# A change to a kernel

A Trainium2 kernel in raw Bass. Each change is traced through the code before it is run; then its result is given, and at the end why.

## The inputs

The reference program's inputs, by name, type and shape:

~~~text
x: float32 [128, 64, 256]
adj: float32 [64, 64]
L0_gnn_Wg0: float32 [256, 256]
L0_gnn_bg0: float32 [256]
L0_gnn_Wg1: float32 [256, 256]
L0_gnn_bg1: float32 [256]
L0_gnn_Wih: float32 [4, 1024, 256]
L0_gnn_Whh: float32 [4, 1024, 256]
L0_gnn_bih: float32 [4, 1024]
L0_gnn_bhh: float32 [4, 1024]
L1_gnn_W1: float32 [256, 512]
L1_gnn_W2: float32 [512, 1024]
L1_gnn_W3: float32 [1024, 256]
L2_gnn_W1: float32 [256, 128]
L2_gnn_b1: float32 [128]
L2_gnn_W2: float32 [128, 256]
L2_gnn_b2: float32 [256]
L3_gnn_W_lin: float32 [256, 256]
L3_gnn_W_val: float32 [256, 256]
L3_gnn_a: float32 [4, 64]
L3_gnn_W_out: float32 [256, 256]
L3_gnn_src: int32 [512]
L3_gnn_dst: int32 [512]
~~~

## The kernel

This version passes the check below. Parts that the changes do not touch are left out, as marked.

~~~python
from contextlib import ExitStack
import concourse.bass as bass
from concourse import mybir
ALU = mybir.AluOpType
ACT = mybir.ActivationFunctionType
F32 = mybir.dt.float32
BF16 = mybir.dt.bfloat16
I32 = mybir.dt.int32
AX_X = mybir.AxisListType.X
BATCH, T, D = 128, 64, 256
P = 128
GB = 16
NGRP = BATCH // GB
GT = GB * T
TILES = GT // P
HALF = TILES // 2
HN = HALF * P
EDGES = 512
HEADS = 4
# ... lines 20 to 24 left out
def prepare(nc, dram, keep):
    N = T
    with ExitStack() as ctx:
        def sb(name, shape, dt=F32):
            return ctx.enter_context(nc.sbuf_tensor(name, shape, dt))
        def sem(name):
            return ctx.enter_context(nc.semaphore(name))
        ps = ctx.enter_context(nc.psum_tensor("ps_prep", [P, 8, 512], F32))
# ... lines 33 to 38 left out
        ident = keep["ident"]
        ones = sb("ones", [N, P])
# ... lines 41 to 84 left out
        made = sem("consts_made")
# ... lines 86 to 101 left out
        def _(sp):
            for half in range(2):
                rows = slice(half * N, half * N + N)
# ... lines 105 to 145 left out
        def _(dve):
            done = [0]
            def link(ins):
                done[0] += 1
                ins.then_inc(link_s, 1)
                dve.wait_ge(link_s, done[0])
# ... lines 152 to 193 left out
            link(v.tensor_tensor(w["bias"][:, :], w["bias"][:, :], w["bih"][:, :], ALU.add))
# ... lines 195 to 198 left out
            STEP = 24
            with dve.Fori(0, steps_k) as k:
                base = dve.snap(k * STEP)
# ... lines 202 to 274 left out
            PER = CHAIN + 8
            with dve.Fori(0, PASSES) as it:
                base = dve.snap(it * PER)
# ... lines 278 to 413 left out
            bdu, bdut = keep["bd_U"], keep["bd_UT"]
            link(v.memset(bdu[:, :], 0.0))
            link(v.memset(bdut[:, :], 0.0))
            for half in range(2):
                r = slice(half * N, half * N + N)
                link(v.tensor_copy(bdu[r, r], ps[r, 6, 0:N]))
                link(v.tensor_copy(bdut[r, r], ps[r, 6, N:2 * N]))
def col(ap):
# ... lines 422 to 441 stand in the diff
    for p in range(2, MAX_SKIP + 1):
        units += [(p, 0, step, fc) for step in range(p) for fc in range(2)]
    return units
UNITS = lstm_units()
FIRST_UNIT = {p: min(u for u, x in enumerate(UNITS) if x[0] == p) for p in range(1, MAX_SKIP + 1)}
def gates_of(step):
    return (0, 2, 3) if step == 0 else (0, 2, 1, 3)
def f_count(u):
    return sum(1 for x in UNITS[:u] if x[2] > 0)
def windows(buf, kc, p, tile, step):
    if p == 1:
        return buf[:, kc, tile * 512:(tile + 1) * 512]
# ... lines 454 to 460 left out
def layers_0_1(nc, dram, keep):
    with ExitStack() as ctx:
        def sb(name, shape, dt=F32):
            return ctx.enter_context(nc.sbuf_tensor(name, shape, dt))
        def sem(name):
            return ctx.enter_context(nc.semaphore(name))
        w = keep["w"]
        ps = ctx.enter_context(nc.psum_tensor("ps_a", [P, 8, 512], F32))
        X = sb("a_x", [P, TILES, D])
        XR = sb("a_xr", [P, TILES, D])
        AXT = sb("a_axt", [P, 2, GT])
        Y = sb("a_y", [P, TILES, D])
        arena = sb("a_arena", [P, 16384])
        H1T = arena[:, 0:2048].rearrange("p (c n) -> p c n", c=2)
        HT = arena[:, 2048:4096].rearrange("p (c n) -> p c n", c=2)
        HB = arena[:, 4096:6144].rearrange("p (c n) -> p c n", c=2)
# ... lines 477 to 483 left out
        stats = sb("a_stats", [P, HALF, 6])
        mv = sb("a_mv", [P, HALF, 2])
        var = sb("a_var", [P, HALF])
        rstd = sb("a_rstd", [P, HALF])
        mhalf = sb("a_mhalf", [P, HALF])
        ident, bda, bdw = keep["ident"], keep["bd_adjT"], keep["bd_wT"]
        x_in = sem("x_loaded")
# ... lines 491 to 501 left out
        x1_sb = sem("x1_sb")
# ... lines 503 to 507 left out
        x2_ps, x2_sb = sem("x2_ps"), sem("x2_sb")
        var_ready, rstd_ready = sem("var_ready"), sem("rstd_ready")
        stored = sem("x2_stored")
        dve_passed = sem("a_dve_passed")
        own = sem("dve_own")
# ... lines 513 to 515 left out
        LN_CALLS = 4
        block = ctx.enter_context(nc.Block())
        @block.sync
        def _(sp):
            src = dram["x"].rearrange("(g t p) d -> g p t d", p=P, t=TILES)
            dst = dram["x2"].rearrange("(g t p) d -> g p t d", p=P, t=TILES)
# ... lines 522 to 538 left out
        def _(pe):
            mm = nc.tensor.matmul
# ... lines 541 to 547 left out
            with pe.Fori(0, NGRP) as i:
# ... lines 549 to 573 left out
                for u, (p, tile, step, fc) in enumerate(UNITS):
# ... lines 575 to 578 left out
                    src = HT if p == 1 else HB
# ... lines 580 to 646 left out
        def _(act):
            a = nc.scalar.activation
            keep["weights_wait"](act)
            with act.Fori(0, NGRP) as i:
# ... lines 651 to 677 left out
                for h in range(2):
                    act.wait_ge(s1_ps, i * 2 + (h + 1))
                    a(S1[:, 4 * h:4 * h + 4, :], ps[:, 4 * h:4 * h + 4, :], ACT.Relu).then_inc(s1_sb, 1)
                for h in range(2):
                    act.wait_ge(ws_ps, i * 2 + (h + 1))
                    a(WS[:, h, 0:2, :], ps[:, 4 * h:4 * h + 2, :], ACT.Copy).then_inc(ws_act, 1)
                for h in range(2):
                    for oc in range(0, 8, 2):
                        act.wait_ge(s2_ps, i * 16 + (8 * h + oc + 1))
                        a(S2[:, h, oc, :], ps[:, 4 * h + oc % 4, :], ACT.Relu).then_inc(s2_act, 1)
                for h in range(2):
                    act.wait_ge(y3_ps, i * 2 + (h + 1))
                    a(Y[:, 4 * h:4 * h + 4, :], ps[:, 4 * h:4 * h + 2, :], ACT.Copy).then_inc(y3_sb, 1)
        @block.vector
        def _(dve):
            v = nc.vector
            keep["weights_wait"](dve)
            per = keep["dve_links_a"]
            v.memset(var[:, :], 0.0).then_inc(x2_sb, 2)
# ... lines 697 to 703 stand in the diff
                    dve.wait_ge(own, turn + n_own[0])
                for h in range(2):
                    dve.wait_ge(y_ps, i * 2 + (h + 1))
                    v.tensor_tensor(Y[:, 4 * h:4 * h + 4, :],
                                    ps[:, 4 * h:4 * h + 2, :].rearrange("p b (t n) -> p (b t) n", n=D),
                                    across(w["bg1"], HALF), ALU.add).then_inc(y_sb, 1)
                for u, (p, tile, step, fc) in enumerate(UNITS):
# ... lines 711 to 714 left out
                    if step == 0:
# ... lines 716 to 722 left out
                    if last_step:
                        out = windows(HB, fc, p, tile, step)
                        if step > 0 and fc == 0:
                            dve.wait_ge(xpart, i * NF + (f_count(u) + 2))
                    else:
                        out = cells(HS[:, step % 2, fc, :], p)
                    dve.wait_ge(tc_sb, i * NU + (u + 1))
                    v.tensor_tensor(out, cells(g[3], p), cells(g[2], p), ALU.mult).then_inc(h_sb, 1)
                for h in range(2):
                    dve.wait_ge(ht_ps, i * 2 + (h + 1))
                    if h == 0:
                        keep["wait_stored"](dve, stored, i)
                    ins = v.tensor_tensor(XR[:, 4 * h:4 * h + 4, :], X[:, 4 * h:4 * h + 4, :],
# ... lines 736 to 743 stand in the diff
                for h in range(2):
                    for oc in range(1, 8, 2):
                        dve.wait_ge(s2_ps, i * 16 + (8 * h + oc + 1))
                        v.tensor_scalar(S2[:, h, oc, :], ps[:, 4 * h + oc % 4, :], 0.0, None, ALU.max)\
                            .then_inc(s2_dve, 1)
                for h in range(2):
                    dve.wait_ge(x2_ps, i * 2 + (h + 1))
# ... lines 751 to 758 stand in the diff
def layers_2_3(nc, dram, keep):
# ... lines 760 to 765 stand in the diff
        def sem(name):
            return ctx.enter_context(nc.semaphore(name))
        ps = ctx.enter_context(nc.psum_tensor("ps_b", [P, 8, 512], F32))
        ident, bdu, bdut = keep["ident"], keep["bd_U"], keep["bd_UT"]
        W1 = sb("b_W1", [P, 2, 128])
        b1 = sb("b_b1", [P, 1])
        W2 = sb("b_W2", [P, D])
# ... lines 773 to 779 stand in the diff
        src_f = sb("b_src_f", [P, EDGES])
        dst_f = sb("b_dst_f", [P, EDGES])
        ecol_i = sb("b_ecol_i", [P, 2, CH], I32)
        ecol = sb("b_ecol", [P, 2, CH])
        node_i = sb("b_node_i", [P, 1], I32)
        node = sb("b_node", [P, 1])
        col_i = sb("b_col_i", [P, P], I32)
        colm = sb("b_colm", [P, P])
        SRC = sb("b_src1h", [P, EDGES])
        DST = sb("b_dst1h", [P, EDGES])
# ... lines 790 to 813 stand in the diff
        PRO = sb("b_pro", [P, 2, CH, 8, N])
        PT = sb("b_pt", [P, 2, HEADS, N])
        YT = sb("b_yt", [P, 2, GT])
        stats = sb("b_stats", [P, HALF, 6])
        mv = sb("b_mv", [P, HALF, 2])
        var = sb("b_var", [P, HALF])
        rstd = sb("b_rstd", [P, HALF])
        mhalf = sb("b_mhalf", [P, HALF])
        w_in = sem("b_weights")
        const = sem("b_const")
        prep = sem("b_prep")
        aa_in, aa_ps, z_in, z_ps, loga_sb = sem("aa_in"), sem("aa_ps"), sem("z_in"), sem("z_ps"), sem("loga_sb")
        x_in = sem("b_x_loaded")
        ux_ps, ux_sb = sem("ux_ps"), sem("ux_sb")
        hid_ps, hid_sb = sem("hid_ps"), sem("hid_sb")
        o2_ps, o2_sb = sem("o2_ps"), sem("o2_sb")
        x3_ps, x3_sb = sem("x3_ps"), sem("x3_sb")
# ... lines 831 to 837 stand in the diff
                                                       sem("rg_ps"), sem("at_sb"))
        pro_sb, pt_ps, pt_sb, yt_ps, yt_sb = sem("pro_sb"), sem("pt_ps"), sem("pt_sb"), sem("yt_ps"), sem("yt_sb")
        fin_ps, fin_sb = sem("fin_ps"), sem("fin_sb")
        var_ready, rstd_ready = sem("b_var_ready"), sem("b_rstd_ready")
        stored = sem("out_stored")
        dve_passed, pe_passed = sem("b_dve_passed"), sem("b_pe_passed")
        own = sem("b_dve_own")
        LN_CALLS = 4
        block = ctx.enter_context(nc.Block())
        @block.sync
# ... lines 848 to 854 stand in the diff
                    .then_inc(w_in, 16)
            for q, name in enumerate(("src", "dst")):
                sp.dma_start(ecol_i[:, q, :], dram[name + "_col"]).then_inc(w_in, 16)
            sp.dma_start(adjT[:, :], dram["adjT"]).then_inc(w_in, 16)
            sp.dma_start(W1[:, :, :], dram["L2_W1"].rearrange("(c p) n -> p c n", p=P)).then_inc(w_in, 16)
            sp.dma_start(b1[:, :], dram["L2_b1"].rearrange("(p o) -> p o", o=1)).then_inc(w_in, 16)
            sp.dma_start(W2[:, :], dram["L2_W2"]).then_inc(w_in, 16)
            sp.dma_start(b2[:, :], dram["L2_b2"].rearrange("(o d) -> o d", o=1).to_broadcast([P, D])).then_inc(w_in, 16)
            for q, name in enumerate(("W_linT", "W_valT")):
                sp.dma_start(Wlv[:, :, q * D:(q + 1) * D], dram[name].rearrange("(c p) n -> p c n", p=P))\
                    .then_inc(w_in, 16)
            sp.dma_start(Wout[:, :, :], dram["W_outT"].rearrange("(c p) n -> p c n", p=P)).then_inc(w_in, 16)
# ... lines 867 to 882 stand in the diff
            g.memset(mhalf[:, :], -0.5).then_inc(const, 1)
            g.memset(ones[:, :], 1.0).then_inc(const, 1)
            g.memset(eps[:, :], 1e-8).then_inc(const, 1)
            g.memset(APAD[:, :, :], 0.0).then_inc(const, 1)
            g.iota(node_i[:, :], pattern=[[0, 1]], base=0, channel_multiplier=1).then_inc(const, 1)
            g.iota(col_i[:, :], pattern=[[0, 2], [1, N]], base=0, channel_multiplier=0).then_inc(const, 1)
            pool.wait_ge(const, 6)
            with pool.Fori(0, NGRP * LN_CALLS) as n:
                pool.wait_ge(var_ready, n + 1)
                g.tensor_tensor(rstd[:, :], var[:, :], mhalf[:, :], ALU.pow).then_inc(rstd_ready, 1)
        @block.tensor
        def _(pe):
            mm = nc.tensor.matmul
# ... lines 896 to 1068 stand in the diff
            done = [0]
            def made(ins):
                done[0] += 1
                ins.then_inc(prep, 1)
                dve.wait_ge(prep, done[0])
            dve.wait_ge(const, 6)
# ... lines 1075 to 1081 stand in the diff
            made(v.tensor_copy(ecol[:, :, :], ecol_i[:, :, :]))
# ... lines 1083 to 1149 stand in the diff
                            SRCT[:, c, :].rearrange("p (o n) -> p o n", o=1).to_broadcast([P, 8, N]),
# ... lines 1151 to 1164 stand in the diff
    dram = dict(x=x, adj=adj, adjT=adjT, L2_W1=L2_W1, L2_b1=L2_b1, L2_W2=L2_W2, L2_b2=L2_b2, W_linT=W_linT,
                W_valT=W_valT, W_outT=W_outT, a=a, src=src, dst=dst, src_col=src_col,
                dst_col=dst_col, out=out)
    dram["x2"] = nc.dram_tensor("x2_scratch", (BATCH * T, D), F32).ap()
    with ExitStack() as ctx:
        keep = {n: ctx.enter_context(nc.sbuf_tensor(n, [P, P], F32))
                for n in ("ident", "bd_adjT", "bd_wT", "bd_U", "bd_UT")}
        weights_in = ctx.enter_context(nc.semaphore("weights_in"))
        stored_credit = 0
        def wait_stored(eng, stored, i):
            eng.wait_ge(stored, i * 16 + 16)
        keep["wait_stored"] = wait_stored
        with ExitStack() as ctx_w:
            def sb(name, shape):
                return ctx_w.enter_context(nc.sbuf_tensor(name, shape, F32))
# ... lines 1180 to 1186 left out
            loads = [(w["bg0"][:, :], bg0.rearrange("(o d) -> o d", o=1)),
# ... lines 1188 to 1191 left out
                     (w["W1"][:, :, :], L1_W1.rearrange(by_rows, p=P)),
# ... lines 1193 to 1196 left out
            def load_weights(sp):
                for d, s in loads:
                    sp.dma_start(d, s).then_inc(weights_in, 16)
            keep["load_weights"] = load_weights
            keep["weights_wait"] = lambda eng: eng.wait_ge(weights_in, 16 * len(loads))
            keep["dve_links_a"] = LINKS_A
            prepare(nc, dram, keep)
            layers_0_1(nc, dram, keep)
# ... lines 1205 to 1211 stand in the diff
    import concourse.bacc as _bacc
    from concourse import mybir as _mybir
    from concourse.bass_utils import run_bass_kernel_spmd as _run
    i = {k: _np.asarray(v) for k, v in inputs.items()}
    def by_chunk(b):
        return b.reshape(MAX_SKIP, 8, P).transpose(2, 0, 1).reshape(P, MAX_SKIP * 8)
    laid = dict(
        x=i["x"].reshape(BATCH * T, D), adj=i["adj"], adjT=i["adj"].T, Wg0=i["L0_gnn_Wg0"], bg0=i["L0_gnn_bg0"],
# ... lines 1220 to 1224 left out
        dst=i["L3_gnn_dst"], src_col=i["L3_gnn_src"].reshape(-1, P).T, dst_col=i["L3_gnn_dst"].reshape(-1, P).T)
# ... lines 1226 to 1235 left out
~~~

## The check

Each version is built for the chip and then run in the instruction-level simulator with its race detector on. The run must end, and the outputs must be finite and agree with the reference within bounds. A version can fail by a data race, a semaphore race, a deadlock, NaN or inf, wrong values, a read of memory that it has not written, or a refusal by the build. The simulator fills memory that was never written with NaN and refuses most reads of bytes that still belong to an earlier tile. The race detector takes semaphore waits and drains, with what follows from them, as order. Queue order serves between TensorE's matmuls and transposes, except in the row-tile case below; on another engine it does not order a compute instruction's write after an earlier compute instruction's read, whatever the distance. It also counts as data races, when nothing orders them, two engines on one PSUM bank and 32-partition quadrant, reads included; two matmuls from different row tiles of one tiling mode into one bank and quadrant; and two Pool instructions in which different Q7 cores both read or both write the same 16 partitions, the cores being counted from each operand's start partition. A wait on an engine's compute instruction covers its earlier compute instructions. Most reads of SBUF or PSUM bytes last written under another tensor's name are refused, padding included.

## Change 1, to the kernel above

~~~diff
--- before.py
+++ after.py
@@ -422,20 +422,25 @@
     return ap.rearrange("p (n o) -> p n o", o=1)
 def settle(eng, passed):
     eng.sem_inc(passed, 1)
-def layer_norm(nc, eng, link, ln, half, src, dst, turn, stats, mv, var, rstd, var_ready, rstd_ready, passed):
+FIRST = (0, 0)
+def at(turn, per, n):
+    j, k = turn
+    return add(j * (2 * per), k * per + n)
+def add(base, n):
+    return base + n
+def layer_norm(nc, eng, link, ln_value, rows, stats, mv, var, rstd, var_ready, rstd_ready, passed):
     v = nc.vector
     for t in range(HALF):
-        ins = v.bn_stats(stats[:, t, :], src[:, t, :])
+        ins = v.bn_stats(stats[:, t, :], rows[:, t, :])
     link(ins)
     settle(eng, passed)
     for t in range(HALF):
         ins = v.bn_aggr(mv[:, t, :], stats[:, t, :])
     link(ins)
     v.tensor_scalar(var[:, :], mv[:, :, 1], LN_EPS, None, ALU.add).then_inc(var_ready, 1)
-    eng.wait_ge(rstd_ready, turn * ln[1] + (ln[0] + 1))
-    ln[0] += 1
+    eng.wait_ge(rstd_ready, ln_value[0] + 1)
     for t in range(HALF):
-        ins = v.tensor_scalar(dst[:, t, :], src[:, t, :], mv[:, t, 0:1], rstd[:, t:t + 1], ALU.subtract, ALU.mult)
+        ins = v.tensor_scalar(rows[:, t, :], rows[:, t, :], mv[:, t, 0:1], rstd[:, t:t + 1], ALU.subtract, ALU.mult)
     return ins
 def lstm_units():
     units = [(1, tile, 0, fc) for tile in range(2) for fc in range(2)]
@@ -697,7 +702,6 @@
             with dve.Fori(0, NGRP) as i:
                 turn = dve.snap(i * per)
                 n_own = [0]
-                ln = [0, LN_CALLS]
                 def link(ins):
                     n_own[0] += 1
                     ins.then_inc(own, 1)
@@ -736,8 +740,8 @@
                                           ps[:, 4 * h:4 * h + 2, :].rearrange("p b (t n) -> p (b t) n", n=D),
                                           ALU.add)
                     link(ins)
-                    layer_norm(nc, dve, link, ln, h, XR[:, 4 * h:4 * h + 4, :], XR[:, 4 * h:4 * h + 4, :], i, stats,
-                               mv, var, rstd, var_ready, rstd_ready, dve_passed).then_inc(x1_sb, 1)
+                    layer_norm(nc, dve, link, [i * LN_CALLS + (0 + h)], XR[:, 4 * h:4 * h + 4, :], stats, mv, var,
+                               rstd, var_ready, rstd_ready, dve_passed).then_inc(x1_sb, 1)
                 for h in range(2):
                     dve.wait_ge(ws_ps, i * 2 + (h + 1))
                     v.tensor_copy(WS[:, h, 2:4, :], ps[:, 4 * h + 2:4 * h + 4, :]).then_inc(ws_dve, 1)
@@ -751,8 +755,8 @@
                     link(v.tensor_tensor(XR[:, 4 * h:4 * h + 4, :], XR[:, 4 * h:4 * h + 4, :],
                                          ps[:, 4 * h + 2:4 * h + 4, :].rearrange("p b (t n) -> p (b t) n", n=D),
                                          ALU.add))
-                    layer_norm(nc, dve, link, ln, h, XR[:, 4 * h:4 * h + 4, :], XR[:, 4 * h:4 * h + 4, :], i, stats,
-                               mv, var, rstd, var_ready, rstd_ready, dve_passed).then_inc(x2_sb, 1)
+                    layer_norm(nc, dve, link, [i * LN_CALLS + (2 + h)], XR[:, 4 * h:4 * h + 4, :], stats, mv, var,
+                               rstd, var_ready, rstd_ready, dve_passed).then_inc(x2_sb, 1)
                 assert n_own[0] == per, n_own[0]
 def across(row, n):
     return row[:, :].rearrange("p (o d) -> p o d", o=1).to_broadcast([P, n, D])
@@ -760,6 +764,7 @@
     N = T
     CH = EDGES // P
     ROWS = GB * HEADS
+    NH = N // 2
     with ExitStack() as ctx:
         def sb(name, shape, dt=F32):
             return ctx.enter_context(nc.sbuf_tensor(name, shape, dt))
@@ -773,7 +778,7 @@
         b2 = sb("b_b2", [P, D])
         Wlv = sb("b_Wlv", [P, 2, 2 * D])
         Wout = sb("b_Wout", [P, 2, D])
-        APAD = sb("b_apad", [P, 2, 2 * ROWS - HEADS])
+        APAD = sb("b_apad", [P, 2, ROWS - HEADS + P])
         adjT = sb("b_adjT", [N, N])
         src_i = sb("b_src_i", [P, EDGES], I32)
         dst_i = sb("b_dst_i", [P, EDGES], I32)
@@ -790,24 +795,26 @@
         GS = sb("b_gs", [P, EDGES])
         SRCT = sb("b_srcT", [P, CH, N])
         DSTT = sb("b_dstT", [P, CH, P])
-        NEG = sb("b_neg", [ROWS, N, EDGES], BF16)
-        LOGA = sb("b_loga", [ROWS, EDGES])
-        ones = sb("b_ones", [N, ROWS])
-        eps = sb("b_eps", [ROWS, 1])
+        SRClo = SRC[0:NH, :]
+        SRChi = sb("b_src1h_hi", [NH, EDGES])
+        NEG = sb("b_neg", [P, NH, EDGES], BF16)
+        LOGA = sb("b_loga", [P, EDGES])
+        ones = sb("b_ones", [N, P])
+        eps = sb("b_eps", [P, 1])
         X = sb("b_x", [P, TILES, D])
-        XR = sb("b_xr", [P, TILES, D])
+        XR2 = sb("b_xr", [P, 2, TILES, D])
         FT = sb("b_ft", [P, 2, GT])
         HT = sb("b_ht", [P, GT])
         Y = sb("b_y", [P, TILES, D])
-        QV = sb("b_qv", [P, TILES, 2 * D])
+        QV2 = sb("b_qv", [P, 2, TILES, 2 * D])
         ABS = sb("b_abs", [P, 2, EDGES])
         LR = sb("b_lrelu", [P, 2, 2, EDGES])
-        ES = sb("b_es", [ROWS, EDGES])
+        ES = sb("b_es", [P, EDGES])
         EX = sb("b_ex", [ROWS, EDGES])
         JUNK = 8
-        mjunk = sb("b_mjunk", [ROWS, JUNK, EDGES], BF16)
-        m = sb("b_m", [ROWS, N])
-        mT = sb("b_mT", [N, ROWS])
+        mjunk = sb("b_mjunk", [P, JUNK, EDGES], BF16)
+        m = sb("b_m", [P, NH])
+        mT = sb("b_mT", [NH, P])
         EXT = sb("b_ext", [P, CH, ROWS])
         RD = sb("b_rd", [N, ROWS])
         AT = sb("b_at", [P, CH, ROWS])
@@ -831,7 +838,7 @@
         xt_ps, xt_sb = sem("xt_ps"), sem("xt_sb")
         qv_ps, qv_sb = sem("qv_ps"), sem("qv_sb")
         pair_ps, abs_sb, lr_sb = sem("pair_ps"), sem("abs_sb"), sem("lr_sb")
-        score_ps = sem("score_ps")
+        score_ps, es_sb = sem("score_ps"), sem("es_sb")
         m_sb, mT_ps, mT_sb, mg_ps, d_sb, ex_sb = (sem("m_sb"), sem("mT_ps"), sem("mT_sb"), sem("mg_ps"), sem("d_sb"),
                                                   sem("ex_sb"))
         ext_ps, ext_sb, den_ps, rd_sb, rg_ps, at_sb = (sem("ext_ps"), sem("ext_sb"), sem("den_ps"), sem("rd_sb"),
@@ -848,7 +855,7 @@
         def _(sp):
             src = dram["x2"].rearrange("(g t p) d -> g p t d", p=P, t=TILES)
             dst = dram["out"].rearrange("(g t p) d -> g p t d", p=P, t=TILES)
-            sp.sem_inc(stored, 16)
+            sp.sem_inc(stored, 32)
             two = [(src_i, "src"), (dst_i, "dst")]
             for tile, name in two:
                 sp.dma_start(tile[:, :], dram[name].rearrange("(o e) -> o e", o=1).to_broadcast([P, EDGES]))\
@@ -867,16 +874,20 @@
             sp.wait_ge(const, 6)
             for head in range(HEADS):
                 c, s = head // 2, head % 2
-                sp.dma_start(APAD[s * N:(s + 1) * N, c, ROWS - HEADS + head:ROWS - HEADS + head + 1],
-                             dram["a"][head, :].rearrange("(f o) -> f o", o=1)).then_inc(w_in, 16)
+                for at in (ROWS - HEADS + head, 2 * ROWS - HEADS + head):
+                    sp.dma_start(APAD[s * N:(s + 1) * N, c, at:at + 1],
+                                 dram["a"][head, :].rearrange("(f o) -> f o", o=1)).then_inc(w_in, 16)
             sp.dma_start(X[:, :, :], src[0]).then_inc(x_in, 16)
             for g in range(NGRP):
                 if g + 1 < NGRP:
                     sp.wait_ge(x3_sb, 2 * (g + 1))
                     sp.dma_start(X[:, :, :], src[g + 1]).then_inc(x_in, 16)
-                sp.wait_ge(fin_sb, 2 * (g + 2))
-                sp.dma_start(dst[g], XR[:, :, :]).then_inc(stored, 16)
-            sp.wait_ge(stored, 16 * (NGRP + 1))
+                if g >= 1:
+                    sp.wait_ge(fin_sb, 2 * (g + 1))
+                    sp.dma_start(dst[g - 1], XR2[:, (g - 1) % 2, :, :]).then_inc(stored, 16)
+            sp.wait_ge(fin_sb, 2 * (NGRP + 1))
+            sp.dma_start(dst[NGRP - 1], XR2[:, (NGRP - 1) % 2, :, :]).then_inc(stored, 16)
+            sp.wait_ge(stored, 16 * (NGRP + 2))
         @block.gpsimd
         def _(pool):
             g = nc.gpsimd
@@ -896,173 +907,214 @@
             pe.wait_ge(aa_in, 1)
             mm(ps[0:N, 0, :], adjT[:, :], DST[0:N, :], start=True, stop=True).then_inc(aa_ps, 1)
             pe.wait_ge(z_in, 1)
-            mm(ps[0:ROWS, 1, :], ones[:, :], ES[0:N, :], start=True, stop=True).then_inc(z_ps, 1)
+            mm(ps[:, 1, :], ones[:, :], ES[0:N, :], start=True, stop=True).then_inc(z_ps, 1)
             pe.wait_ge(loga_sb, 1)
-            with pe.Fori(0, NGRP) as i:
-                pe.wait_ge(x_in, i * 16 + 16)
-                for h in range(2):
-                    if h == 1:
-                        pe.wait_ge(fin_sb, i * 2 + 2)
+            def spectral(turn, h, step):
+                if step == 0:
+                    pe.wait_ge(x_in, at(turn, 16, 16))
+                    if h == 0:
+                        pe.wait_ge(fin_sb, at(turn, 2, 0))
+                    else:
+                        pe.wait_ge(x3_sb, at(turn, 2, 1))
                     for c in range(2):
                         for t in range(HALF):
-                            last = mm(ps[:, 4 * h + c, t * P:(t + 1) * P], X[:, 4 * h + t, c * P:(c + 1) * P],
+                            last = mm(ps[:, 5 + c, t * P:(t + 1) * P], X[:, 4 * h + t, c * P:(c + 1) * P],
                                       bdu[:, :], start=True, stop=True)
                     last.then_inc(ux_ps, 1)
-                for h in range(2):
-                    pe.wait_ge(ux_sb, i * 2 + (h + 1))
+                elif step == 1:
+                    pe.wait_ge(ux_sb, at(turn, 2, h + 1))
                     for kc in range(2):
-                        last = mm(ps[:, 4 * h + 2, :], W1[:, kc, :], FT[:, kc, h * HN:(h + 1) * HN],
+                        last = mm(ps[:, 7, :], W1[:, kc, :], FT[:, kc, h * HN:(h + 1) * HN],
                                   start=(kc == 0), stop=(kc == 1))
                     last.then_inc(hid_ps, 1)
-                for h in range(2):
-                    pe.wait_ge(hid_sb, i * 2 + (h + 1))
+                elif step == 2:
+                    pe.wait_ge(hid_sb, at(turn, 2, h + 1))
                     for t in range(HALF):
-                        last = mm(ps[:, 4 * h + t // 2, (t % 2) * D:(t % 2 + 1) * D],
+                        last = mm(ps[:, 5 + t // 2, (t % 2) * D:(t % 2 + 1) * D],
                                   HT[:, (4 * h + t) * P:(4 * h + t + 1) * P], W2[:, :], start=True, stop=True)
                     last.then_inc(o2_ps, 1)
-                for h in range(2):
-                    pe.wait_ge(o2_sb, i * 2 + (h + 1))
+                else:
+                    pe.wait_ge(o2_sb, at(turn, 2, h + 1))
                     for u in range(2):
-                        last = mm(ps[:, 4 * h + 2 + u, :], bdut[:, :], Y[:, 4 * h + 2 * u:4 * h + 2 * u + 2, :],
+                        last = mm(ps[:, 5 + u, :], bdut[:, :], Y[:, 4 * h + 2 * u:4 * h + 2 * u + 2, :],
                                   start=True, stop=True)
                     last.then_inc(x3_ps, 1)
-                for h in range(2):
-                    pe.wait_ge(x3_sb, i * 2 + (h + 1))
+            def queries(turn, par):
+                for h in range(2):
+                    pe.wait_ge(x3_sb, at(turn, 2, h + 1))
                     for c in range(2):
                         for t in range(HALF):
-                            last = nc.tensor.transpose(ps[:, 4 * h + c, t * P:(t + 1) * P],
-                                                       XR[:, 4 * h + t, c * P:(c + 1) * P], ident[:, :])
+                            last = nc.tensor.transpose(ps[:, 2 * h + c, t * P:(t + 1) * P],
+                                                       XR2[:, par, 4 * h + t, c * P:(c + 1) * P], ident[:, :])
                     last.then_inc(xt_ps, 1)
-                for h in range(2):
-                    pe.wait_ge(xt_sb, i * 2 + (h + 1))
+                pe.wait_ge(es_sb, at(turn, 1, 1))
+                for h in range(2):
+                    pe.wait_ge(xt_sb, at(turn, 2, 1 if h == 0 else 2))
                     for t in range(HALF):
                         for kc in range(2):
-                            last = mm(ps[:, 4 * h + t, :], FT[:, kc, (4 * h + t) * P:(4 * h + t + 1) * P],
+                            last = mm(ps[:, 4 * (1 - h) + t, :], FT[:, kc, (4 * h + t) * P:(4 * h + t + 1) * P],
                                       Wlv[:, kc, :], start=(kc == 0), stop=(kc == 1))
                     last.then_inc(qv_ps, 1)
-                pe.wait_ge(qv_sb, i * 2 + 2)
-                def pairs(b):
-                    r = slice((b % 2) * N, (b % 2 + 1) * N)
-                    if b >= 2:
-                        pe.wait_ge(lr_sb, i * GB + (b - 1))
-                    for c in range(2):
-                        last = mm(ps[:, 2 * (b % 2) + c, :], QV[r, b // 2, c * P:(c + 1) * P], GS[r, :],
-                                  start=True, stop=True)
-                    last.then_inc(pair_ps, 1)
-                def scores(b):
-                    pe.wait_ge(lr_sb, i * GB + (b + 1))
-                    for c in range(2):
-                        at = ROWS - HEADS - HEADS * b
-                        last = mm(ps[0:ROWS, 4, :], APAD[:, c, at:at + ROWS], LR[:, b % 2, c, :],
-                                  start=(b == 0 and c == 0), stop=(b == GB - 1 and c == 1))
-                    last.then_inc(score_ps, 1)
-                pairs(0)
-                for b in range(1, GB):
-                    pairs(b)
-                    scores(b - 1)
-                scores(GB - 1)
-                pe.wait_ge(m_sb, i + 1)
-                settle(pe, pe_passed)
-                nc.tensor.transpose(ps[0:N, 5, 0:ROWS], m[:, :], ident[0:ROWS, 0:ROWS]).then_inc(mT_ps, 1)
-                pe.wait_ge(mT_sb, i + 1)
-                settle(pe, pe_passed)
-                mm(ps[0:ROWS, 6, :], mT[:, :], SRC[0:N, :], start=True, stop=True).then_inc(mg_ps, 1)
-                pe.wait_ge(ex_sb, i + 1)
+            def pairs(turn, par, b):
+                r = slice((b % 2) * N, (b % 2 + 1) * N)
+                if b >= 2:
+                    pe.wait_ge(lr_sb, at(turn, GB, b - 1))
+                for c in range(2):
+                    last = mm(ps[:, 2 * (b % 2) + c, :], QV2[r, par, b // 2, c * P:(c + 1) * P], GS[r, :],
+                              start=True, stop=True)
+                last.then_inc(pair_ps, 1)
+            def scores(turn, b):
+                pe.wait_ge(lr_sb, at(turn, GB, b + 1))
+                if b == 0:
+                    pe.wait_ge(fin_sb, at(turn, 2, 2))
+                for c in range(2):
+                    col0 = ROWS - HEADS - HEADS * b
+                    last = mm(ps[:, 4, :], APAD[:, c, col0:col0 + P], LR[:, b % 2, c, :],
+                              start=(b == 0 and c == 0), stop=(b == GB - 1 and c == 1))
+                last.then_inc(score_ps, 1)
+            def softmax(turn):
+                pe.wait_ge(m_sb, at(turn, 1, 1))
+                nc.tensor.transpose(ps[0:NH, 5, 0:P], m[:, :], ident[:, :]).then_inc(mT_ps, 1)
+                pe.wait_ge(mT_sb, at(turn, 1, 1))
+                mm(ps[0:ROWS, 6, :], mT[:, 0:ROWS], SRClo, start=True, stop=False)
+                mm(ps[0:ROWS, 6, :], mT[:, ROWS:P], SRChi[:, :], start=False, stop=True).then_inc(mg_ps, 1)
+                pe.wait_ge(ex_sb, at(turn, 1, 1))
                 settle(pe, pe_passed)
                 for c in range(CH):
                     last = nc.tensor.transpose(ps[:, 7, c * ROWS:(c + 1) * ROWS], EX[:, c * P:(c + 1) * P],
                                                ident[0:ROWS, 0:ROWS])
                 last.then_inc(ext_ps, 1)
-                pe.wait_ge(ext_sb, i + 1)
+                pe.wait_ge(ext_sb, at(turn, 1, 1))
                 for c in range(CH):
                     last = mm(ps[0:N, 5, 0:ROWS], SRCT[:, c, :], EXT[:, c, :], start=(c == 0), stop=(c == CH - 1))
                 last.then_inc(den_ps, 1)
-                pe.wait_ge(rd_sb, i + 1)
+                pe.wait_ge(rd_sb, at(turn, 1, 1))
                 for c in range(CH):
                     last = mm(ps[:, 6, c * ROWS:(c + 1) * ROWS], SRC[0:N, c * P:(c + 1) * P], RD[:, :], start=True,
                               stop=True)
                 last.then_inc(rg_ps, 1)
-                def node_matrices(t):
-                    pe.wait_ge(pro_sb, i * TILES + (t + 1))
-                    if t >= 2:
-                        pe.wait_ge(pt_sb, i * TILES + (t - 1))
-                    for c in range(CH):
-                        last = mm(ps[:, t % 2, :], DSTT[:, c, :], PRO[:, t % 2, c, :, :], start=(c == 0),
-                                  stop=(c == CH - 1))
-                    last.then_inc(pt_ps, 1)
-                def values(t):
-                    pe.wait_ge(pt_sb, i * TILES + (t + 1))
-                    if t >= 2:
-                        pe.wait_ge(yt_sb, i * TILES + (t - 1))
-                    for b in range(2):
-                        r = slice(b * N, (b + 1) * N)
-                        for c in range(2):
-                            last = mm(ps[:, 2 + 2 * (t % 2) + b, c * P:(c + 1) * P],
-                                      QV[r, t, D + c * P:D + (c + 1) * P], PT[r, t % 2, 2 * c:2 * c + 2, :],
-                                      start=True, stop=True)
-                    last.then_inc(yt_ps, 1)
-                node_matrices(0)
-                for t in range(1, TILES):
-                    node_matrices(t)
-                    values(t - 1)
-                values(TILES - 1)
-                for h in range(2):
-                    pe.wait_ge(yt_sb, i * TILES + (4 * h + 4))
-                    if h == 0:
-                        pe.wait_ge(pt_sb, i * TILES + TILES)
+            def node_matrices(turn, t):
+                pe.wait_ge(pro_sb, at(turn, TILES, t + 1))
+                if t >= 2:
+                    pe.wait_ge(pt_sb, at(turn, TILES, t - 1))
+                for c in range(CH):
+                    last = mm(ps[:, t % 2, :], DSTT[:, c, :], PRO[:, t % 2, c, :, :], start=(c == 0),
+                              stop=(c == CH - 1))
+                last.then_inc(pt_ps, 1)
+            def values(turn, par, t):
+                pe.wait_ge(pt_sb, at(turn, TILES, t + 1))
+                if t >= 2:
+                    pe.wait_ge(yt_sb, at(turn, TILES, t - 1))
+                for b in range(2):
+                    r = slice(b * N, (b + 1) * N)
+                    for c in range(2):
+                        last = mm(ps[:, 2 + 2 * (t % 2) + b, c * P:(c + 1) * P],
+                                  QV2[r, par, t, D + c * P:D + (c + 1) * P], PT[r, t % 2, 2 * c:2 * c + 2, :],
+                                  start=True, stop=True)
+                last.then_inc(yt_ps, 1)
+            def one_turn(turn, nxt, par):
+                pairs(turn, par, 0)
+                for b in range(1, GB + 1):
+                    if b < GB:
+                        pairs(turn, par, b)
+                    scores(turn, b - 1)
+                    if nxt and b % 2 == 0:
+                        spectral(nxt, (b // 2 - 1) // 4, (b // 2 - 1) % 4)
+                if nxt:
+                    queries(nxt, 1 - par)
+                    pe.wait_ge(qv_sb, at(nxt, 2, 2))
+                softmax(turn)
+                node_matrices(turn, 0)
+                for t in range(1, TILES + 1):
+                    if t < TILES:
+                        node_matrices(turn, t)
+                    values(turn, par, t - 1)
+                pe.wait_ge(yt_sb, at(turn, TILES, TILES))
+                for h in range(2):
                     for t in range(HALF):
                         for kc in range(2):
-                            last = mm(ps[:, 6 - 2 * h + t // 2, (t % 2) * D:(t % 2 + 1) * D],
+                            last = mm(ps[:, 4 + 2 * h + t // 2, (t % 2) * D:(t % 2 + 1) * D],
                                       YT[:, kc, (4 * h + t) * P:(4 * h + t + 1) * P], Wout[:, kc, :],
                                       start=(kc == 0), stop=(kc == 1))
                     last.then_inc(fin_ps, 1)
+            for h in range(2):
+                for step in range(4):
+                    spectral((0, 0), h, step)
+            queries((0, 0), 0)
+            pe.wait_ge(qv_sb, 2)
+            with pe.Fori(0, NGRP // 2 - 1) as j:
+                one_turn((j, 0), (j, 1), 0)
+                one_turn((j, 1), (j, 2), 1)
+            j = NGRP // 2 - 1
+            one_turn((j, 0), (j, 1), 0)
+            one_turn((j, 1), None, 1)
         @block.scalar
         def _(act):
             a = nc.scalar.activation
             act.wait_ge(z_ps, 1)
             act.wait_ge(w_in, B_DMAS * 16)
             act.wait_ge(const, 6)
-            a(LOGA[:, :], ps[0:ROWS, 1, :], ACT.Ln, bias=eps[:, 0:1]).then_inc(loga_sb, 1)
-            with act.Fori(0, NGRP) as i:
-                for h in range(2):
-                    act.wait_ge(ux_ps, i * 2 + (h + 1))
-                    a(FT[:, :, h * HN:(h + 1) * HN], ps[:, 4 * h:4 * h + 2, :], ACT.Copy).then_inc(ux_sb, 1)
-                for h in range(2):
-                    act.wait_ge(hid_ps, i * 2 + (h + 1))
-                    a(HT[:, h * HN:(h + 1) * HN], ps[:, 4 * h + 2, :], ACT.Relu, bias=b1[:, 0:1]).then_inc(hid_sb, 1)
-                for h in range(2):
-                    act.wait_ge(xt_ps, i * 2 + (h + 1))
-                    a(FT[:, :, h * HN:(h + 1) * HN], ps[:, 4 * h:4 * h + 2, :], ACT.Copy).then_inc(xt_sb, 1)
-                for h in range(2):
-                    act.wait_ge(qv_ps, i * 2 + (h + 1))
-                    a(QV[:, 4 * h:4 * h + 4, :], ps[:, 4 * h:4 * h + 4, :], ACT.Copy).then_inc(qv_sb, 1)
+            a(LOGA[:, :], ps[:, 1, :], ACT.Ln, bias=eps[:, 0:1]).then_inc(loga_sb, 1)
+            def spectral(turn, h, step):
+                if step == 0:
+                    act.wait_ge(ux_ps, at(turn, 2, h + 1))
+                    a(FT[:, :, h * HN:(h + 1) * HN], ps[:, 5:7, :], ACT.Copy).then_inc(ux_sb, 1)
+                elif step == 1:
+                    act.wait_ge(hid_ps, at(turn, 2, h + 1))
+                    a(HT[:, h * HN:(h + 1) * HN], ps[:, 7, :], ACT.Relu, bias=b1[:, 0:1]).then_inc(hid_sb, 1)
+            def queries(turn, par):
+                for h in range(2):
+                    act.wait_ge(xt_ps, at(turn, 2, h + 1))
+                    a(FT[:, :, h * HN:(h + 1) * HN], ps[:, 2 * h:2 * h + 2, :], ACT.Copy).then_inc(xt_sb, 1)
+                for h in range(2):
+                    act.wait_ge(qv_ps, at(turn, 2, h + 1))
+                    b = 4 * (1 - h)
+                    a(QV2[:, par, 4 * h:4 * h + 4, :], ps[:, b:b + 4, :], ACT.Copy).then_inc(qv_sb, 1)
+            def one_turn(turn, nxt, par):
                 for b in range(GB):
-                    act.wait_ge(pair_ps, i * GB + (b + 1))
+                    act.wait_ge(pair_ps, at(turn, GB, b + 1))
                     if b >= 1:
-                        act.wait_ge(lr_sb, i * GB + b)
+                        act.wait_ge(lr_sb, at(turn, GB, b))
                     a(ABS[:, :, :], ps[:, 2 * (b % 2):2 * (b % 2) + 2, :], ACT.Abs, scale=0.4).then_inc(abs_sb, 1)
-                act.wait_ge(mT_ps, i + 1)
-                a(mT[:, :], ps[0:N, 5, 0:ROWS], ACT.Copy).then_inc(mT_sb, 1)
-                act.wait_ge(d_sb, i + 1)
-                a(EX[:, :], ES[:, :], ACT.Exp).then_inc(ex_sb, 1)
-                act.wait_ge(ext_ps, i + 1)
+                    if nxt and b % 2 == 0 and b > 0:
+                        spectral(nxt, (b // 2 - 1) // 4, (b // 2 - 1) % 4)
+                if nxt:
+                    queries(nxt, 1 - par)
+                act.wait_ge(mT_ps, at(turn, 1, 1))
+                a(mT[:, :], ps[0:NH, 5, 0:P], ACT.Copy).then_inc(mT_sb, 1)
+                act.wait_ge(d_sb, at(turn, 1, 1))
+                a(EX[:, :], ES[0:ROWS, :], ACT.Exp).then_inc(ex_sb, 1)
+                act.wait_ge(ext_ps, at(turn, 1, 1))
                 a(EXT[:, :, :], ps[:, 7, 0:CH * ROWS].rearrange("p (c r) -> p c r", c=CH), ACT.Copy)\
                     .then_inc(ext_sb, 1)
-                for t in range(TILES):
-                    act.wait_ge(pt_ps, i * TILES + (t + 1))
-                    for b in range(2):
-                        r = slice(b * N, (b + 1) * N)
-                        last = a(PT[r, t % 2, :, :],
-                                 ps[r, t % 2, b * HEADS * N:(b + 1) * HEADS * N].rearrange("p (h n) -> p h n", n=N),
-                                 ACT.Copy)
-                    last.then_inc(pt_sb, 1)
-                    act.wait_ge(yt_ps, i * TILES + (t + 1))
-                    o = ps[:, 2 + 2 * (t % 2):4 + 2 * (t % 2), 0:D].rearrange("p b (c s n) -> p b c s n", c=2, s=2)
-                    y = YT[:, :, t * P:(t + 1) * P].rearrange("p c (b n) -> p b c n", b=2)
-                    for s in range(2):
-                        r = slice(s * N, (s + 1) * N)
-                        last = a(y[r, :, :, :], o[r, :, :, s, :], ACT.Copy)
-                    last.then_inc(yt_sb, 1)
+                for t in range(TILES + 1):
+                    if t < TILES:
+                        act.wait_ge(pt_ps, at(turn, TILES, t + 1))
+                        for b in range(2):
+                            r = slice(b * N, (b + 1) * N)
+                            last = a(PT[r, t % 2, :, :],
+                                     ps[r, t % 2, b * HEADS * N:(b + 1) * HEADS * N]
+                                     .rearrange("p (h n) -> p h n", n=N), ACT.Copy)
+                        last.then_inc(pt_sb, 1)
+                    if t > 0:
+                        q = t - 1
+                        act.wait_ge(yt_ps, at(turn, TILES, q + 1))
+                        o = ps[:, 2 + 2 * (q % 2):4 + 2 * (q % 2), 0:D].rearrange("p b (c s n) -> p b c s n", c=2, s=2)
+                        y = YT[:, :, q * P:(q + 1) * P].rearrange("p c (b n) -> p b c n", b=2)
+                        for s in range(2):
+                            r = slice(s * N, (s + 1) * N)
+                            last = a(y[r, :, :, :], o[r, :, :, s, :], ACT.Copy)
+                        last.then_inc(yt_sb, 1)
+            for h in range(2):
+                for step in range(2):
+                    spectral((0, 0), h, step)
+            queries((0, 0), 0)
+            with act.Fori(0, NGRP // 2 - 1) as j:
+                one_turn((j, 0), (j, 1), 0)
+                one_turn((j, 1), (j, 2), 1)
+            j = NGRP // 2 - 1
+            one_turn((j, 0), (j, 1), 0)
+            one_turn((j, 1), None, 1)
         @block.vector
         def _(dve):
             v = nc.vector
@@ -1075,7 +1127,9 @@
             dve.wait_ge(w_in, B_DMAS * 16)
             made(v.tensor_copy(node[:, :], node_i[:, :]))
             made(v.tensor_scalar(EXT[:, 0, 0:1], node[:, :], float(N), -float(N), ALU.is_ge, ALU.mult))
+            made(v.tensor_scalar(EXT[:, 0, 1:2], EXT[:, 0, 0:1], 0.5, None, ALU.mult))
             made(v.tensor_tensor(node[:, :], node[:, :], EXT[:, 0, 0:1], ALU.add))
+            made(v.tensor_scalar(RD[0:NH, 0:1], node[0:NH, :], float(NH), None, ALU.add))
             made(v.tensor_copy(colm[:, :], col_i[:, :]))
             made(v.tensor_copy(src_f[:, :], src_i[:, :]))
             made(v.tensor_copy(dst_f[:, :], dst_i[:, :]))
@@ -1083,67 +1137,76 @@
             made(v.tensor_scalar(SRC[:, :], src_f[:, :], node[:, 0:1], None, ALU.is_equal))
             v.tensor_scalar(DST[:, :], dst_f[:, :], node[:, 0:1], None, ALU.is_equal).then_inc(aa_in, 1)
             dve.wait_ge(aa_in, 1)
+            made(v.tensor_scalar(SRChi[:, :], src_f[0:NH, :], RD[0:NH, 0:1], None, ALU.is_equal))
             made(v.tensor_tensor(GS[:, :], SRC[:, :], DST[:, :], ALU.add))
             for c in range(CH):
                 made(v.tensor_scalar(SRCT[:, c, :], colm[:, 0:N], ecol[:, 0, c:c + 1], None, ALU.is_equal))
                 made(v.tensor_scalar(DSTT[:, c, :], colm[:, :], ecol[:, 1, c:c + 1], None, ALU.is_equal))
             dve.wait_ge(aa_ps, 1)
             v.tensor_tensor(ES[0:N, :], ps[0:N, 0, :], SRC[0:N, :], ALU.mult).then_inc(z_in, 1)
-            for n in range(N):
-                made(v.tensor_scalar(NEG[:, n, :], src_f[0:ROWS, :], float(n), -1e30, ALU.not_equal, ALU.mult))
+            made(v.tensor_scalar(src_f[:, :], src_f[:, :], EXT[:, 0, 1:2], None, ALU.add))
+            for n in range(NH):
+                made(v.tensor_scalar(NEG[:, n, :], src_f[:, :], float(n), -1e30, ALU.not_equal, ALU.mult))
+            v.memset(var[:, :], 0.0).then_inc(fin_sb, 2)
             dve.wait_ge(loga_sb, 1)
-            per = keep["dve_links_b"]
-            v.memset(var[:, :], 0.0).then_inc(fin_sb, 2)
-            with dve.Fori(0, NGRP) as i:
-                turn = dve.snap(i * per)
-                n_own = [0]
-                ln = [0, LN_CALLS]
-                def link(ins):
-                    n_own[0] += 1
-                    ins.then_inc(own, 1)
-                    dve.wait_ge(own, turn + n_own[0])
-                for h in range(2):
-                    dve.wait_ge(o2_ps, i * 2 + (h + 1))
+            v.memset(m[:, :], 0.0).then_inc(es_sb, 1)
+            def link(ins):
+                n_own[0] += 1
+                ins.then_inc(own, 1)
+                dve.wait_ge(own, add(link_base[0], n_own[0]))
+            def finish_rows(turn, h, ln_at, dst, banks, x, done_sem):
+                rows = dst[:, 4 * h:4 * h + 4, :]
+                link(v.tensor_tensor(rows, x[:, 4 * h:4 * h + 4, :],
+                                     ps[:, banks:banks + 2, :].rearrange("p b (t n) -> p (b t) n", n=D), ALU.add))
+                ln_value[0] = ln_at
+                layer_norm(nc, dve, link, ln_value, rows, stats, mv, var, rstd, var_ready, rstd_ready, dve_passed)\
+                    .then_inc(done_sem, 1)
+            def spectral(turn, par, h, step):
+                if step == 2:
+                    dve.wait_ge(o2_ps, at(turn, 2, h + 1))
                     v.tensor_tensor(Y[:, 4 * h:4 * h + 4, :],
-                                    ps[:, 4 * h:4 * h + 2, :].rearrange("p b (t n) -> p (b t) n", n=D),
-                                    across(b2, HALF), ALU.add).then_inc(o2_sb, 1)
-                for h in range(2):
-                    dve.wait_ge(x3_ps, i * 2 + (h + 1))
+                                    ps[:, 5:7, :].rearrange("p b (t n) -> p (b t) n", n=D), across(b2, HALF),
+                                    ALU.add).then_inc(o2_sb, 1)
+                elif step == 3:
+                    dve.wait_ge(x3_ps, at(turn, 2, h + 1))
                     if h == 0:
-                        keep["wait_stored"](dve, stored, i)
-                    link(v.tensor_tensor(XR[:, 4 * h:4 * h + 4, :], X[:, 4 * h:4 * h + 4, :],
-                                         ps[:, 4 * h + 2:4 * h + 4, :].rearrange("p b (t n) -> p (b t) n", n=D),
-                                         ALU.add))
-                    layer_norm(nc, dve, link, ln, h, XR[:, 4 * h:4 * h + 4, :], XR[:, 4 * h:4 * h + 4, :], i, stats,
-                               mv, var, rstd, var_ready, rstd_ready, dve_passed).then_inc(x3_sb, 1)
+                        dve.wait_ge(stored, at(turn, 16, 16))
+                    finish_rows(turn, h, h if turn is FIRST else at(turn, LN_CALLS, h - 2), XR2[:, par, :, :], 5, X, x3_sb)
+            def one_turn(turn, nxt, par):
+                XR = XR2[:, par, :, :]
                 for b in range(GB):
-                    dve.wait_ge(abs_sb, i * GB + (b + 1))
+                    dve.wait_ge(abs_sb, at(turn, GB, b + 1))
                     if b >= 2:
-                        dve.wait_ge(score_ps, i * GB + (b - 1))
+                        dve.wait_ge(score_ps, at(turn, GB, b - 1))
                     v.scalar_tensor_tensor(LR[:, b % 2, :, :], ps[:, 2 * (b % 2):2 * (b % 2) + 2, :], 0.6,
                                            ABS[:, :, :], ALU.mult, ALU.add).then_inc(lr_sb, 1)
-                dve.wait_ge(score_ps, i * GB + GB)
-                link(v.tensor_tensor(ES[:, :], ps[0:ROWS, 4, :], LOGA[:, :], ALU.add))
+                    if nxt and b % 2 == 0 and b > 0:
+                        spectral(nxt, 1 - par, (b // 2 - 1) // 4, (b // 2 - 1) % 4)
+                if nxt:
+                    spectral(nxt, 1 - par, 1, 3)
+                dve.wait_ge(score_ps, at(turn, GB, GB))
+                v.tensor_tensor(ES[:, :], ps[:, 4, :], LOGA[:, :], ALU.add).then_inc(es_sb, 1)
+                dve.wait_ge(es_sb, at(turn, 1, 2))
                 settle(dve, dve_passed)
-                for n in range(N):
+                for n in range(NH):
                     last = v.tensor_tensor_reduce(mjunk[:, n % JUNK, :], ES[:, :], NEG[:, n, :], 1.0, -3e38, ALU.add,
                                                   ALU.max, m[:, n:n + 1])
-                    if n % JUNK == JUNK - 1 and n < N - 1:
+                    if n % JUNK == JUNK - 1 and n < NH - 1:
                         link(last)
                         settle(dve, dve_passed)
                 last.then_inc(m_sb, 1)
-                dve.wait_ge(mg_ps, i + 1)
-                v.tensor_tensor(ES[:, :], ES[:, :], ps[0:ROWS, 6, :], ALU.subtract).then_inc(d_sb, 1)
-                dve.wait_ge(den_ps, i + 1)
+                dve.wait_ge(mg_ps, at(turn, 1, 1))
+                v.tensor_tensor(ES[0:ROWS, :], ES[0:ROWS, :], ps[0:ROWS, 6, :], ALU.subtract).then_inc(d_sb, 1)
+                dve.wait_ge(den_ps, at(turn, 1, 1))
                 link(v.tensor_scalar(RD[:, :], ps[0:N, 5, 0:ROWS], TINY, None, ALU.max))
                 v.reciprocal(RD[:, :], RD[:, :]).then_inc(rd_sb, 1)
-                dve.wait_ge(rg_ps, i + 1)
+                dve.wait_ge(rg_ps, at(turn, 1, 1))
                 v.tensor_tensor(AT[:, :, :], EXT[:, :, :],
                                 ps[:, 6, 0:CH * ROWS].rearrange("p (c r) -> p c r", c=CH), ALU.mult).then_inc(at_sb, 1)
-                dve.wait_ge(at_sb, i + 1)
+                dve.wait_ge(at_sb, at(turn, 1, 1))
                 for t in range(TILES):
                     if t >= 2:
-                        dve.wait_ge(pt_ps, i * TILES + (t - 1))
+                        dve.wait_ge(pt_ps, at(turn, TILES, t - 1))
                     for c in range(CH):
                         last = v.tensor_tensor(
                             PRO[:, t % 2, c, :, :],
@@ -1151,14 +1214,23 @@
                             col(AT[:, c, 8 * t:8 * t + 8]).to_broadcast([P, 8, N]), ALU.mult)
                     last.then_inc(pro_sb, 1)
                 for h in range(2):
-                    dve.wait_ge(fin_ps, i * 2 + (h + 1))
-                    link(v.tensor_tensor(XR[:, 4 * h:4 * h + 4, :], XR[:, 4 * h:4 * h + 4, :],
-                                         ps[:, 6 - 2 * h:8 - 2 * h, :].rearrange("p b (t n) -> p (b t) n", n=D),
-                                         ALU.add))
-                    layer_norm(nc, dve, link, ln, h, XR[:, 4 * h:4 * h + 4, :], XR[:, 4 * h:4 * h + 4, :], i, stats,
-                               mv, var, rstd, var_ready, rstd_ready, dve_passed).then_inc(fin_sb, 1)
-                assert n_own[0] == per, n_own[0]
-B_DMAS = 16
+                    dve.wait_ge(fin_ps, at(turn, 2, h + 1))
+                    finish_rows(turn, h, at(turn, LN_CALLS, (4 if nxt else 2) + h), XR, 4 + 2 * h, XR, fin_sb)
+            n_own, link_base, ln_value = [0], [0], [0]
+            for h in range(2):
+                spectral(FIRST, 0, h, 2)
+                spectral(FIRST, 0, h, 3)
+            first, per = n_own[0], keep["dve_links_b"]
+            with dve.Fori(0, NGRP // 2 - 1) as j:
+                n_own[0], link_base[0] = first, dve.snap(j * (2 * per))
+                one_turn((j, 0), (j, 1), 0)
+                one_turn((j, 1), (j, 2), 1)
+                assert n_own[0] == first + 2 * per, n_own[0] - first
+            j = NGRP // 2 - 1
+            link_base[0] = (j - 1) * 2 * per
+            one_turn((j, 0), (j, 1), 0)
+            one_turn((j, 1), None, 1)
+B_DMAS = 20
 def build(nc, x, adj, adjT, Wg0, bg0, Wg1, bg1, WihT, WhhT, bih, bhh, L1_W1, L1_W2, L1_W3, L2_W1, L2_b1, L2_W2, L2_b2,
           W_linT, W_valT, W_outT, a, src, dst, src_col,
           dst_col, out):
@@ -1205,7 +1277,7 @@
         keep["dve_links_b"] = LINKS_B
         layers_2_3(nc, dram, keep)
 LINKS_A = 24
-LINKS_B = 21
+LINKS_B = 16
 _OUT = (BATCH, T, D)
 def kernel(**inputs):
     import numpy as _np
~~~

### Trace

1. Hunks in order.
- `layer_norm`: works in place on `rows`; the wait value becomes `ln_value[0] + 1`. New `at`, `add`, `FIRST`.
- Layers 0/1: `i * LN_CALLS + (0 + h)` and `(2 + h)`.
- Tiles: APAD 188 wide; NEG [128, 32, 512]; LOGA, ES, m, mjunk on 128 rows; mT [32, 128]; SRChi new; XR2 and QV2 doubled.
- Semaphores: `es_sb` added; `stored` credit 32; B_DMAS 20; LINKS_B 16.
- SP: stores run one turn late. PE, ACT, DVE: turn T+1's spectral part (banks 5-7) goes between turn T's pairs (banks 0-3) and scores (bank 4).
- DVE prep: SRChi, halved NEG, shifted `src_f`.

2. LN counts in layers 0/1. Per group the calls are x1 h=0,1, then x2 h=0,1: 4i+0, 1, 2, 3, each waited plus one. That is the call order.

3. LN counts in layers 2/3. FIRST uses 0, 1. Turn T makes two spectral calls for T+1: `at(turn, LN_CALLS, h - 2)` = 4(T+1)+h-2 = 4T+2+h. Its final calls use 4T+4+h. T=0 gives 2, 3, 4, 5; T=6 gives 26 to 29; T=7 (`nxt` None) gives 28+2+h = 30, 31. The total of 32 equals the Pool loop `NGRP * LN_CALLS`.

4. Links. Each `finish_rows` makes 3. A turn has 6 spectral, 3 in the max loop (n=7, 15, 23), 1 for RD, 6 final: 16 = LINKS_B. The prologue makes 6. Loop trip j starts at 32j+6; after j=2 the count is 6+96 = 102. The tail keeps `n_own` at 38 and sets `link_base[0]` to 2·2·16 = 64: 102. It agrees.

5. Doubled scores. APAD has entries at columns 60+head and 124+head. `col0` = 60-4b, so rows 4b+head and 64+4b+head receive the score. At b=15 the window is 0..127 and holds both; at b=0 it is 60..187, inside 188. DMAs: 12 others plus 8 are 20.

6. Node halves. EXT column 0 is 0 or -64, column 1 is 0 or -32. After `src_f` is shifted, partitions 64..127 compare src-32 with n in 0..31, so they cover nodes 32..63. RD[0:32] holds p+32, and SRChi compares it with `src_f` before the shift. Is `src_f` needed unshifted later? SRC and SRChi precede the shift and only NEG follows it. The gather `mT[:, 0:ROWS]` with SRClo plus `mT[:, ROWS:P]` with SRChi gives each row its own node's max. Both have K=32 from partition 0, one row tile, so their accumulation order stands.

7. Unwritten memory. Rows 64..127 of ES come from bank 4 (128 rows written by the scores) and LOGA (bank 1 through 128 columns of `ones`). EX reads ES[0:64]. SRChi is complete before `es_sb` reaches 1, which PE awaits in `queries`. This also covers GS, SRCT and DSTT.

8. Banks 5-7 in the interleave. Could step 0 for T+1 overwrite the last final rows of T-1? `pe.wait_ge(fin_sb, at(turn, 2, 0))` for T+1 is 2T+2, that is the credit 2 plus T turns: DVE has read banks 4-7. Step 1 writes bank 7 after `ux_sb`; step 2 writes 5, 6 after `hid_sb`, which follows ACT's ux read; step 3 waits `o2_sb`. For h=1, step 0 waits `x3_sb` 2(T+1)+1, the end of the h=0 read.

9. Bank 4. Scores at b=0 wait `fin_sb` 2T+2, which frees it from the previous final rows. The queries' first half writes banks 4-7 after `es_sb` ≥ T+2 (for T+1): memset 1 plus T+1 turns, so ES has read bank 4. `x3_sb` for both halves frees 5 and 6. The second half writes banks 0-3 after `xt_sb` 2; the transposes there followed `scores(15)`, which waited `lr_sb` 16. Softmax starts only after `qv_sb` 2(T+2), so bank 5 is free of ACT's read.

10. Tail of a turn. Node matrices use 0, 1; values 2 to 5; final 4 to 7 after `yt_sb` 8. Values(1) writes bank 5 after `rd_sb`; bank 6 is read by AT before `pro_sb`. PT slot 0 at t=2 is rewritten after ACT waited `yt_ps` 1 at its t=1, so `values(0)` has read it. The next turn's pairs write banks 0-3 after PE waited every `pt_sb` and `yt_sb`.

11. Row tiles. Pairs on rows 64..127 use banks 2, 3; values with b=0 on rows 0..63 also use bank 2 at even t. `pe.wait_ge(yt_sb, at(turn, TILES, TILES))` and the `lr_sb` 16 wait stand between those uses, so no overlap exists.

12. Stores and XR2. Writing x3 of T waits `stored` 16T+16. After store T-2 the count is 32+16(T-1) = 16T+16. Could store T-1 supply part of it? It needs `fin_sb` of turn T-1, which DVE raises only after that wait. As the Trainium skill warns, partial counts of two flying DMAs may mix; here only one counts. The last two may overlap, but the final wait 16·10 = 32+8·16 needs all.

13. X. The reload for g+1 waits `x3_sb` 2(g+1): DVE has read both halves, and PE earlier still. PE's `x_in` is 16T+16.

14. Deadlock. PE runs the spectral steps at b=2..16. ACT runs them at 2..14 and needs none at the last. DVE runs them at 2..14 and step (1,3) afterwards, before ES. At b=8 PE issues step 3 after `scores(7)`, which needs LR(7); DVE's step follows LR(8), which needs pairs(8), issued earlier. `scores(8)` then needs only LR(8). At b=10 PE waits `x3_sb`, raised before LR(9). At b=16 it waits `o2_sb` from DVE's b=14 step. SP: iteration g=T-1 waits x3 of T-1 (raised in turn T-2), loads X, waits the end of T-2, stores T-2; DVE needs that in turn T-1. No cycle.

15. DVE and ACT order. ABS is reused after `lr_sb`; LR after `score_ps`, and across turns ES waited score 16. The mjunk slots repeat after a link. AT, PRO and m are reused after `fin_ps` and `mg_ps`, which PE raises past their readers. FT: ACT's `ux` write follows the PE increment issued after the qv matmuls. QV2's other half was last read by `values` of T-1, before `qv_ps`.

16. Removed `settle` calls on PE before the m transpose and the gather: `m_sb` and `mT_sb` waits remain and order the data.

17. Space: NEG frees 32768 bytes per partition; XR2 8192, QV2 16384, SRChi 2048, APAD 512 and under 512 more come to less. Operands start at partition 0 or 64 as their engines allow. The loop variable `at` in SP is local to that function, so it does not hide the helper elsewhere.

18. Weighing. No failing access or count appeared. The riskiest new access is the queries' write of bank 4 while the score row is still to be read; `pe.wait_ge(es_sb, at(turn, 1, 1))` closes it. Lines 896 to 906 before `aa_in` are partly left out and carry the early weight waits. The forecast is a pass.

Verdict before the run: it passes the check (chance of passing: 85 in 100).

### Result

The version passed the check.

## Why change 1 passed

A near version read memory that it had not written, or went out of bounds:

~~~text
RuntimeError: Attempt to read data for sbuf tensor b_rstd (id: 133) accessed memory that's uninitialized
~~~

From that version to this one:

~~~diff
--- before.py
+++ after.py
@@ -423,4 +423,5 @@
 def settle(eng, passed):
     eng.sem_inc(passed, 1)
+FIRST = (0, 0)
 def at(turn, per, n):
     j, k = turn
@@ -1171,5 +1172,5 @@
                     if h == 0:
                         dve.wait_ge(stored, at(turn, 16, 16))
-                    finish_rows(turn, h, at(turn, LN_CALLS, h - 1), XR2[:, par, :, :], 5, X, x3_sb)
+                    finish_rows(turn, h, h if turn is FIRST else at(turn, LN_CALLS, h - 2), XR2[:, par, :, :], 5, X, x3_sb)
             def one_turn(turn, nxt, par):
                 XR = XR2[:, par, :, :]
@@ -1218,6 +1219,6 @@
             n_own, link_base, ln_value = [0], [0], [0]
             for h in range(2):
-                spectral((0, 0), 0, h, 2)
-                spectral((0, 0), 0, h, 3)
+                spectral(FIRST, 0, h, 2)
+                spectral(FIRST, 0, h, 3)
             first, per = n_own[0], keep["dve_links_b"]
             with dve.Fori(0, NGRP // 2 - 1) as j:
~~~

The easiest place to break is the layer-norm wait in layers 2/3, `eng.wait_ge(rstd_ready, ln_value[0] + 1)`. Its value is now computed at each call, while Pool raises `rstd_ready` once per call, in order. By the code, call number n, counted from 0, must wait for n + 1.

The two prologue calls are numbers 0 and 1. The spectral calls that prepare turn T+1 are 4T+2 and 4T+3, and the final calls of turn T are 4T+4 and 4T+5, except in the last turn (T=7), which prepares no other and makes 30 and 31. The line `h if turn is FIRST else at(turn, LN_CALLS, h - 2)` gives exactly the prologue and spectral numbers: h for the prologue, and 4(T+1)+h-2 afterwards.

The near version used `at(turn, LN_CALLS, h - 1)` for every spectral call, the prologue's included. With `(0, 0)` and h=0 that is -1, so the first wait asks for 0 and holds nothing. VectorE then reads `rstd[:, t:t + 1]` before Pool's `ALU.pow` has written it, which is the message's uninitialized `b_rstd`. Its later spectral calls would wait for 4T+4+h, where only 4T+3+h calls have been made; that points to a hang, not run. `FIRST` singles out the prologue, since the loop and the tail pass other tuples.

The trace in hindsight. The forecast was right. Step 3 decided it: "FIRST uses 0, 1", then 2 to 5 for T=0 and 30, 31 for T=7, 32 calls in all. These recount correctly. The links in step 4 (16 a turn, 102 at the tail) and the 20 DMAs in step 5 also hold.

Step 18 is false in "Lines 896 to 906 before `aa_in` are partly left out and carry the early weight waits". The printed code runs from `mm = nc.tensor.matmul` straight to `pe.wait_ge(aa_in, 1)`. The weights reach TensorE through VectorE's `dve.wait_ge(w_in, B_DMAS * 16)`, which comes before it raises `aa_in`.

Step 18 also ranked bank 4 as the riskiest access; the near run shows that the prologue's wait value was the sharper edge. The pass settles the deadlock question of step 14 and the PSUM ordering for the simulator, not for a chip.

To carry over. When a pipelined rewrite computes from a turn number the value with which each call waits for its own result, on a semaphore raised once per call and without credit (here `rstd_ready`), number every call in issue order, prologue included, and check that the first wait is at least 1 and each wait equals the calls made so far, its own included.
